# A change to a kernel

A Trainium2 kernel in Tile for eight cores. Each change is traced through the code before it is run; then its result is given, and at the end why.

## The inputs

From the reference program:

~~~python
kernel_name = 'mk_adaln_ffn_d1_seqx_r4_637a3e'
_drawn_inputs = setup_float32
def setup_float32(seed: int=0):
    np.random.seed(seed)
    _w = jnp.asarray
    def _rec_inputs():
        import jax
        import jax.numpy as jnp
        _rk = jax.random.key(0)
        x = -0.000125 + 0.9999 * jax.random.normal(jax.random.fold_in(_rk, 1), (32, 64, 256), jnp.float32)
        _lenS = 64 - jax.random.randint(jax.random.fold_in(_rk, 7), (32,), 0, max(1, 64 // 4) + 1, jnp.int32)
        _lenS2 = 64 - jax.random.randint(jax.random.fold_in(_rk, 8), (32,), 0, max(1, 64 // 4) + 1, jnp.int32)
        cond_1024 = jax.random.uniform(jax.random.fold_in(_rk, 11), (32, 256), jnp.float32, 0.0, 0.999927)
        return (x, cond_1024)
    x, cond_1024 = _rec_inputs()
    def _L0_cond_setup():
        import jax, jax.numpy as jnp
        import numpy as np
        DT = 0.001
        key = jax.random.key(0)
        k1, k2 = jax.random.split(key)
        inputs = jax.random.normal(k1, (16, 512, 256), dtype=jnp.float32)
        initial_state = jax.random.uniform(k2, (16, 256), dtype=jnp.float32)
        return {'inputs': inputs, 'initial_state': initial_state}
    _L0_cond_all = _L0_cond_setup()
    _L0_cond_in = {k: v for k, v in _L0_cond_all.items() if k in ()}
    del _L0_cond_all
    def _L0_ffn_setup():
        import jax, jax.numpy as jnp
        import numpy as np
        HID, FFN, E, K = (256, 1024, 8, 2)
        CAP_FACTOR = 1.25
        key = jax.random.key(0)
        k1, k2, k3, k4 = jax.random.split(key, 4)
        B, T = (4, 512)
        x = jax.random.normal(k1, (B, T, HID), dtype=jnp.float32)
        router_w = jax.random.normal(k2, (E, HID), dtype=jnp.float32) * 0.02
        w1 = jax.random.normal(k3, (E, HID, FFN), dtype=jnp.float32) * 0.02
        w2 = jax.random.normal(k4, (E, FFN, HID), dtype=jnp.float32) * 0.02
        return {'x': x, 'router_w': router_w, 'w1': w1, 'w2': w2}
    _L0_ffn_all = _L0_ffn_setup()
    _L0_ffn_in = {k: v for k, v in _L0_ffn_all.items() if k in ('router_w', 'w1', 'w2')}
    del _L0_ffn_all
    return {'x': x, 'cond_1024': cond_1024, 'L0_ffn_router_w': _L0_ffn_in['router_w'], 'L0_ffn_w1': _L0_ffn_in['w1'], 'L0_ffn_w2': _L0_ffn_in['w2']}
def setup_float32(seed=0):
    import zlib
    import numpy as np
    out = dict(_drawn_inputs(seed))
    spreads = {}
    factors = {}
    for name, (base, spread) in spreads.items():
        noise = np.random.default_rng([zlib.crc32(name.encode()), seed]).standard_normal(out[name].shape)
        drawn = base * np.exp(spread * noise) if base else spread * noise
        out[name] = jnp.asarray(drawn.astype(out[name].dtype))
    for name, factor in factors.items():
        out[name] = (out[name] * factor).astype(out[name].dtype)
    return out
def setup_inputs():
    return {k: jnp.asarray(v).astype(jnp.bfloat16) for k, v in setup_float32(0).items()}
~~~

## The kernel

This version passes the check below.

~~~python
import numpy as np
import ml_dtypes
import concourse.bass as bass
from concourse import mybir
BF = mybir.dt.bfloat16
F32 = mybir.dt.float32
I32 = mybir.dt.int32
I8 = mybir.dt.int8
U32 = mybir.dt.uint32
ALU = mybir.AluOpType
ACT = mybir.ActivationFunctionType
R = 8
E = 8
J = 16
H = 256
F = 1024
CAP = 640
FIX = float(2**24)
RATE = float(np.float32(0.001)) * FIX
def input_shard_spec():
    eight = ("core_a", "core_b", "hbm")
    return {
        "x": (eight, None, None),
        "cond_1024": (eight, None),
        "L0_ffn_w1": (eight, None, None),
        "L0_ffn_w2": (eight, None, None),
    }
def _constants():
    p = np.arange(128)
    ident = np.eye(128)
    tri = ((p[:, None] <= p[None, :]) & (p[:, None] // 64 == p[None, :] // 64))
    upper = p[:, None] <= p[None, :]
    ones = np.ones((128, 128))
    iota_e = np.tile(np.arange(8), (128, 4))
    iota_j = np.tile(np.arange(1, J + 1), (128, 8))
    return np.concatenate([tri, ident, upper, ones, iota_e, iota_j], 1).astype(ml_dtypes.bfloat16)
def kernel(tc, ins, outs):
    nc = tc.nc
    x, cond, rw = ins["x"], ins["cond_1024"], ins["L0_ffn_router_w"]
    w1, w2 = ins["L0_ffn_w1"], ins["L0_ffn_w2"]
    out = outs[0]
    G = [list(range(R))]
    V, A, P, T = nc.vector, nc.scalar, nc.gpsimd, nc.tensor
    ctab = nc.inline_tensor(_constants())
    r = np.arange(R)
    lower = (r[None, :] < r[:, None]).astype(ml_dtypes.bfloat16)
    mtab = nc.inline_tensor(np.repeat(lower[:, None, :], 128, 1).copy())
    with (
        tc.sbuf_pool(name="sb", bufs=1) as sb,
        tc.psum_pool(name="ps", bufs=1) as ps,
    ):
        xs = sb.tile([128, 2, H], BF, name="xs")
        cr = sb.tile([12, H], BF, name="cr")
        cst = sb.tile([128, 128 * 4 + 32 + 128], BF, name="cst")
        w1s = sb.tile([128, 2, F], BF, name="w1s")
        w2s = sb.tile([128, 8, H], BF, name="w2s")
        mask = sb.tile([128, R], BF, name="mask")
        nc.sync.dma_start(out=xs[:], in_=x.rearrange("(g b) t h -> (b t) g h", b=2))
        A.dma_start(out=cst[:], in_=ctab[:])
        nc.sync.dma_start(out=cr[0:4, :], in_=cond[:, :])
        A.dma_start(out=cr[4:12, :], in_=rw[:, :])
        nc.sync.dma_start(out=w1s[:], in_=w1[0].rearrange("(k p) f -> p k f", p=128))
        A.dma_start(out=w2s[:], in_=w2[0].rearrange("(k p) h -> p k h", p=128))
        pid = P.partition_id()
        P.dma_start(out=mask[:], in_=mtab[bass.ds(pid, 1)].rearrange("a p r -> (a p) r"))
        tri, ident, upper, ones = (cst[:, i * 128 : (i + 1) * 128] for i in range(4))
        iota_e = cst[:, 512:544].rearrange("p (g k e) -> p g k e", g=2, k=2)
        iota_j = cst[:, 544:672].rearrange("p (e j) -> p e j", e=8)
        xall = sb.tile([128, R, 2, H], BF, name="xall")
        call = sb.tile([128, R, 16], BF, name="call")
        xr = sb.tile([128, R, 2, J], BF, name="xr")
        sall = sb.tile([128, R, 256], BF, name="sall")
        yall = sb.tile([128, R, H], BF, name="yall")
        with tc.collective(
            replica_groups=G, shared_outs=[xall[:], call[:], xr[:], sall[:], yall[:]], sems=5
        ) as cc:
            rx = sb.tile([128, 2, H], BF, name="rx")
            V.tensor_scalar(out=rx[:], in0=xs[:], scalar1=0.0, scalar2=None, op0=ALU.max)
            cum = ps.tile([128, 2, 256], F32, name="cum")
            small = ps.tile([128, 512], F32, name="small")
            crt = small[:, 0:24].rearrange("p (k c) -> p k c", k=2)
            for k in range(2):
                T.matmul(crt[:, k, :], lhsT=cr[:, k * 128 : (k + 1) * 128], rhs=ident[0:12, 0:12], start=True, stop=True)
            init = sb.tile([128, 8], F32, name="init")
            c24 = sb.tile([128, 8, 65], I32, name="c24")
            rwt = sb.tile([128, 2, 9], BF, name="rwt")
            V.memset(rwt[:], 1.0)
            V.tensor_scalar(out=init[:].rearrange("p (k b) -> p k b", k=2), in0=crt[:, :, 0:4], scalar1=FIX, scalar2=None, op0=ALU.mult)
            V.tensor_scalar(out=c24[:, :, 0:1].rearrange("p (k b) o -> p k (b o)", k=2), in0=crt[:, :, 0:4], scalar1=FIX, scalar2=None, op0=ALU.mult)
            V.tensor_copy(rwt[:, :, 0:8], crt[:, :, 4:12])
            for k in range(2):
                for g in range(2):
                    T.matmul(cum[:, k, g * 128 : (g + 1) * 128], lhsT=rx[:, g, k * 128 : (k + 1) * 128], rhs=tri, start=True, stop=True)
            V.scalar_tensor_tensor(
                out=c24[:, :, 1:65],
                in0=cum[:].rearrange("p k (b t) -> p (k b) t", t=64),
                scalar=RATE,
                in1=init[:].unsqueeze(2).to_broadcast([128, 8, 64]),
                op0=ALU.mult,
                op1=ALU.add,
            )
            st = sb.tile([128, 2, 256], BF, name="st")
            c8 = c24[:].bitcast(I8).rearrange("p a (t q) -> p a t q", q=4)
            V.tensor_tensor(
                out=st[:].rearrange("p k (b t) -> p (k b) t", t=64),
                in0=c8[:, :, 1:65, 3],
                in1=c8[:, :, 0:64, 3],
                op=ALU.subtract,
            )
            lg = small[:, 32:50].rearrange("p (g e) -> p g e", g=2)
            for g in range(2):
                for k in range(2):
                    T.matmul(lg[:, g, :], lhsT=st[:, k, g * 128 : (g + 1) * 128], rhs=rwt[:, k, :], start=k == 0, stop=k == 1)
            stp = ps.tile([128, 2, 2, 128], BF, name="stp")
            stok = sb.tile([128, 2, H], BF, name="stok")
            for g in range(2):
                for k in range(2):
                    T.transpose(stp[:, g, k, :], st[:, k, g * 128 : (g + 1) * 128], ident)
            A.copy(stok[:], stp[:].rearrange("p g k h -> p g (k h)"))
            mx = sb.tile([128, 2, 8], F32, name="mx")
            mi = sb.tile([128, 2, 8], U32, name="mi")
            act = sb.tile([128, 2, 1], F32, name="act")
            oh = sb.tile([128, 2, 24], BF, name="oh")
            for g in range(2):
                V.max(mx[:, g, :], lg[:, g, 0:8])
            for g in range(2):
                V.max_index(mi[:, g, :], mx[:, g, :], lg[:, g, 0:8])
            V.tensor_scalar(out=act[:], in0=lg[:, :, 8:9], scalar1=0.0, scalar2=None, op0=ALU.is_gt)
            ohk = oh[:, :, 0:16].rearrange("p g (k e) -> p g k e", k=2)
            V.tensor_tensor(out=ohk, in0=iota_e, in1=mi[:, :, 0:2].unsqueeze(3).to_broadcast([128, 2, 2, 8]), op=ALU.is_equal)
            V.tensor_tensor(out=oh[:, :, 16:24], in0=oh[:, :, 0:8], in1=oh[:, :, 8:16], op=ALU.add)
            V.tensor_tensor(out=oh[:, :, 16:24], in0=oh[:, :, 16:24], in1=act[:].to_broadcast([128, 2, 8]), op=ALU.mult)
            pp = small[:, 64:112].rearrange("p (g c) -> p g c", g=2)
            T.matmul(pp[:, 0, :], lhsT=upper, rhs=oh[:, 0, :], start=True, stop=True)
            T.matmul(pp[:, 1, :], lhsT=ones, rhs=oh[:, 0, :], start=True, stop=False)
            T.matmul(pp[:, 1, :], lhsT=upper, rhs=oh[:, 1, :], start=False, stop=True)
            posm = sb.tile([128, 2, 8], F32, name="posm")
            V.tensor_tensor(out=posm[:], in0=pp[:, :, 16:24], in1=oh[:, :, 16:24], op=ALU.mult)
            d = sb.tile([128, 2, 8, J], BF, name="d")
            for g in range(2):
                V.tensor_tensor(out=d[:, g], in0=iota_j, in1=posm[:, g].unsqueeze(2).to_broadcast([128, 8, J]), op=ALU.is_equal)
            xt = ps.tile([128, 2, 8, J], F32, name="xt")
            for k in range(2):
                for g in range(2):
                    T.matmul(xt[:, k], lhsT=stok[:, g, k * 128 : (k + 1) * 128], rhs=d[:, g].rearrange("p e j -> p (e j)"), start=g == 0, stop=g == 1)
            xsend = sb.tile([128, 8, 2, J], BF, name="xsend")
            V.tensor_copy(xsend[:].rearrange("p e k j -> p k e j"), xt[:])
            cc.remote_dma_broadcast_einops(
                xr[:].rearrange("p r k j -> p r (k j)"), xsend[:].rearrange("p e k j -> p e (k j)"), remote_sem=cc.sems[2], rearrange="R p S f -> S p R f"
            )
            cnt = small[:, 128:144]
            for g in range(2):
                T.matmul(cnt, lhsT=ones, rhs=oh[:, g, 0:16], start=g == 0, stop=g == 1)
            cnts = sb.tile([128, 16], BF, name="cnts")
            V.tensor_copy(cnts[:], cnt)
            cc.remote_dma_broadcast_einops(call[:], cnts[:], remote_sem=cc.sems[1], repeat="R p c -> S p R c")
            cc.remote_dma_broadcast_einops(xall[:].rearrange("p r g h -> p r (g h)"), xs[:].rearrange("p g h -> p (g h)"), remote_sem=cc.sems[0], repeat="R p c -> S p R c")
            cc.wait_inc(cc.sems[2], 16, acquire=[xr[:]])
            cc.wait_inc(cc.sems[1], 16, acquire=[call[:]])
            cc.wait_inc(cc.sems[0], 16, acquire=[xall[:]])
            dm = sb.tile([128, 2, 1], F32, name="dm")
            V.tensor_tensor(out=dm[:], in0=mx[:, :, 0:1], in1=mx[:, :, 1:2], op=ALU.subtract)
            th = sb.tile([128, 2, 1], F32, name="th")
            A.activation(th[:], dm[:], ACT.Tanh, scale=500.0)
            gate = sb.tile([128, 2, 2], F32, name="gate")
            V.tensor_scalar(out=gate[:, :, 0:1], in0=th[:], scalar1=0.5, scalar2=0.5, op0=ALU.mult, op1=ALU.add)
            V.tensor_scalar(out=gate[:, :, 1:2], in0=th[:], scalar1=-0.5, scalar2=0.5, op0=ALU.mult, op1=ALU.add)
            og = sb.tile([128, 2, 16], F32, name="og")
            V.tensor_tensor(
                out=og[:].rearrange("p g (k e) -> p g k e", k=2), in0=ohk, in1=gate[:].unsqueeze(3).to_broadcast([128, 2, 2, 8]), op=ALU.mult
            )
            cm = sb.tile([128, 16, R], F32, name="cm")
            V.tensor_tensor(out=cm[:], in0=call[:].rearrange("p r c -> p c r"), in1=mask[:].unsqueeze(1).to_broadcast([128, 16, R]), op=ALU.mult)
            offs = sb.tile([128, 16, 1], F32, name="offs")
            V.reduce_sum(out=offs[:], in_=cm[:], axis=mybir.AxisListType.X)
            pg = sb.tile([128, 2, 16], F32, name="pg")
            V.tensor_tensor(out=pg[:], in0=pp[:, :, 0:16], in1=offs[:].rearrange("p c o -> p (o c)").unsqueeze(1).to_broadcast([128, 2, 16]), op=ALU.add)
            V.scalar_tensor_tensor(out=pg[:], in0=pg[:], scalar=float(CAP), in1=og[:], op0=ALU.is_le, op1=ALU.mult)
            gk = sb.tile([128, 2, 8], F32, name="gk")
            V.tensor_tensor(out=gk[:], in0=pg[:, :, 0:8], in1=pg[:, :, 8:16], op=ALU.add)
            dg = sb.tile([128, 2, 8, J], BF, name="dg")
            for g in range(2):
                V.tensor_tensor(out=dg[:, g], in0=d[:, g], in1=gk[:, g].unsqueeze(2).to_broadcast([128, 8, J]), op=ALU.mult)
            dgt = ps.tile([128, 2, 128], BF, name="dgt", tag="stp")
            for g in range(2):
                T.transpose(dgt[:, g, :], dg[:, g].rearrange("p e j -> p (e j)"), ident)
            ssend = sb.tile([128, 256], BF, name="ssend")
            V.tensor_copy(ssend[:], dgt[:].rearrange("p g t -> p (g t)"))
            cc.remote_dma_broadcast_einops(sall[:], ssend[:], remote_sem=cc.sems[3], repeat="R p c -> S p R c")
            cc.wait_inc(cc.sems[3], 16, acquire=[sall[:]])
            ht = sb.tile([128, 8, 128], BF, name="ht")
            for q in range(4):
                h1 = ps.tile([128, 2, 128], F32, name="h1", bufs=2)
                for f in range(2):
                    for k in range(2):
                        fo = (q * 2 + f) * 128
                        T.matmul(h1[:, f, :], lhsT=w1s[:, k, fo : fo + 128], rhs=xr[:, :, k, :], start=k == 0, stop=k == 1)
                A.activation(ht[:, q * 2 : q * 2 + 2, :], h1[:], ACT.Gelu, scale=1000.0)
            y = ps.tile([128, 512], F32, name="y", tag="yo", bufs=2)
            for f in range(8):
                T.matmul(y[:, 0:256], lhsT=ht[:, f, :], rhs=w2s[:, f, :], start=f == 0, stop=f == 7)
            ysend = sb.tile([128, H], BF, name="ysend")
            V.tensor_copy(ysend[:], y[:, 0:256])
            cc.remote_dma_broadcast_einops(yall[:], ysend[:], remote_sem=cc.sems[4], repeat="R (s j) h -> S (R j) s h", sizes={"j": J})
            cc.wait_inc(cc.sems[4], 16, acquire=[yall[:]])
        ov = out.rearrange("(s g b) t h -> (b t) s g h", s=R, g=2)
        for s in range(R):
            o = sb.tile([128, 2, H], BF, name="o", bufs=4)
            po = ps.tile([128, 2, H], F32, name="po", tag="yo", bufs=2)
            for g in range(2):
                T.matmul(po[:, g, :], lhsT=sall[:, s, g * 128 : (g + 1) * 128], rhs=yall[:, s, :], start=True, stop=True)
            V.tensor_tensor(out=o[:], in0=po[:], in1=xall[:, s], op=ALU.add)
            nc.sync.dma_start(out=ov[:, s], in_=o[:])
~~~

## The check

Each version is built for the chip and then run in the instruction-level simulator with its race detector on. The run must end, and the outputs must be finite and agree with the reference within bounds. A version can fail by a data race, a semaphore race, a deadlock, NaN or inf, wrong values, a read of memory that it has not written, or a refusal by the build. The simulator fills memory that was never written with NaN and refuses most reads of bytes that still belong to an earlier tile. Tile gives a tile its slot at its first write; tiles of one tag take their slots in the order in which the code first writes them, while other ready work may be reordered; a deadlock over slots is found when the kernel is built. The race detector takes semaphore waits and drains, with what follows from them, as order. Queue order serves between TensorE's matmuls and transposes, except in the row-tile case below; on another engine it does not order a compute instruction's write after an earlier compute instruction's read, whatever the distance. It also counts as data races, when nothing orders them, two engines on one PSUM bank and 32-partition quadrant, reads included; two matmuls from different row tiles of one tiling mode into one bank and quadrant; and two Pool instructions in which different Q7 cores both read or both write the same 16 partitions, the cores being counted from each operand's start partition. A wait on an engine's compute instruction covers its earlier compute instructions. Most reads of SBUF or PSUM bytes last written under another tensor's name are refused, padding included.

## Change 1, to the kernel above

~~~diff
--- before.py
+++ after.py
@@ -1,6 +1,7 @@
 import numpy as np
 import ml_dtypes
 import concourse.bass as bass
+from concourse.replica_groups import get_cc_xor_peer_info
 from concourse import mybir
 BF = mybir.dt.bfloat16
 F32 = mybir.dt.float32
@@ -201,8 +202,21 @@
                 T.matmul(y[:, 0:256], lhsT=ht[:, f, :], rhs=w2s[:, f, :], start=f == 0, stop=f == 7)
             ysend = sb.tile([128, H], BF, name="ysend")
             V.tensor_copy(ysend[:], y[:, 0:256])
-            cc.remote_dma_broadcast_einops(yall[:], ysend[:], remote_sem=cc.sems[4], repeat="R (s j) h -> S (R j) s h", sizes={"j": J})
-            cc.wait_inc(cc.sems[4], 16, acquire=[yall[:]])
+            for arm in tc.SwitchCoreId([mybir.EngineType.Pool], n=128):
+                me = arm.logical % 8
+                peer = get_cc_xor_peer_info(arm.logical, me)
+                mask_ = peer.peer_dma_mask
+                pieces = []
+                for s_ in range(8):
+                    dst = bass.Dst(yall[me * 16 : me * 16 + 16, s_, :], rid=peer.peer_routing_id, pnc=peer.peer_pid, write_sem=cc.sems[4].sem)
+                    pieces.append(([bass.Src(ysend[s_ * 16 : s_ * 16 + 16, :])], [dst]))
+                cc.remote_dma_fused([bass.RemoteDMATransfer(pieces=pieces, dma_engine_mask=mask_)])
+                if me == 0:
+                    tot = 0
+                    for r_ in range(8):
+                        mm = get_cc_xor_peer_info(arm.logical + r_, r_).peer_dma_mask
+                        tot += bin(mm).count("1")
+                    cc.wait_inc(cc.sems[4], tot, acquire=[yall[:]])
         ov = out.rearrange("(s g b) t h -> (b t) s g h", s=R, g=2)
         for s in range(R):
             o = sb.tile([128, 2, H], BF, name="o", bufs=4)
~~~

### Trace

1. The diff by hunks.
   - Hunk 1 adds an import, `get_cc_xor_peer_info`; no buffer is touched.
   - Hunk 2 removes `cc.remote_dma_broadcast_einops(yall[:], ysend[:], ...)` on `cc.sems[4]` and the unconditional `cc.wait_inc(cc.sems[4], 16, acquire=[yall[:]])`.
   - Hunk 2 adds a switch over 128 logical cores on Pool. Each arm sends 8 pieces from `ysend` into `yall[me * 16 : me * 16 + 16, s_, :]` at one peer, with `write_sem=cc.sems[4].sem`.
   - Hunk 2 also adds, under `if me == 0:`, a wait for `tot` on `cc.sems[4]` that acquires `yall`.
   - No tag, PSUM tile or SBUF size changes.

2. The removed transfer. `"R (s j) h -> S (R j) s h"` names sender R, and receiver S stands on the right only, so each sender R delivers all 128 rows of its `ysend` to every core S. On each S, rows `R*16 .. R*16+15` of `yall` come from R, for all eight s. Eight senders fill 8 x 16 = 128 partitions by 8 x 256 columns. The old wait of 16 on each core then comes out as two increments per sender. So before the change every core held a full `yall`.

3. The new index layout. With me = 0, piece s_ = 0 moves `ysend[0:16]` into `yall[0:16, 0, :]`, and s_ = 7 moves `ysend[112:128]` into `yall[0:16, 7, :]`. With me = 3, s_ = 4, `ysend[64:80]` goes to `yall[48:64, 4, :]`. With me = 7, s_ = 7, `ysend[112:128]` goes to `yall[112:128, 7, :]`. Each piece is [16, 256] bf16 on both sides, within bounds, partition on dim 0. No two senders share rows. At a given receiver the layout equals the old one, so placement closes cleanly.

4. Which receiver? The arm computes `me = arm.logical % 8` and `peer = get_cc_xor_peer_info(arm.logical, me)`. By its name the second argument is an xor distance. Logical 0: 0 xor 0 = 0. Logical 3: 3 xor 3 = 0. Logical 7: 7 xor 7 = 0. Logical 13: me = 5, 13 xor 5 = 8, the first core of its own eight. The `tot` loop agrees: on a core with me = 0 it asks for the masks of `(arm.logical + r_, r_)` with r_ from 0 to 7, which are just the eight senders aimed at that core. So all eight senders aim at core 0, and each `pieces` entry carries exactly one `dst`. There is no loop over receivers.

5. The count on core 0. Is `tot` the number of increments that arrive? It adds the set bits of each sender's `peer_dma_mask`, the mask also given to `RemoteDMATransfer`. If each engine in the mask signals once per fused transfer, the eight senders deliver `tot`. Whether eight pieces with one shared `write_sem` signal once per engine or once per piece lies in the unprinted builder, and the mask width too. On the printed lines the two sides are built from the same masks, so no fault is shown here.

6. The source on every core. `V.tensor_copy(ysend[:], y[:, 0:256])` writes all 128 partitions and 256 columns of `ysend` before the arm, under that name, and Tile orders a DMA reading it behind that copy. Remote writes into core 0's `yall` come after the collective declares it in `shared_outs`. No earlier instruction on core 0 reads or writes `yall`, so an early arrival from a fast peer overwrites nothing in use. This access is sound on core 0.

7. The wait on the other cores. Python evaluates `if me == 0:` per arm, so the arms for me = 1 .. 7 contain a send and no wait. Does such a core hang? It waits for nothing on `cc.sems[4]`, and nothing is due there, so no deadlock follows from these lines. The send itself has no dependence on a receipt of `yall`.

8. What cores 1 to 7 read next. After the collective every core runs `for s in range(R)` with `T.matmul(po[:, g, :], lhsT=sall[:, s, ...], rhs=yall[:, s, :], start=True, stop=True)`. This loop sits outside the switch and has no test on the core. For core 3: who writes its `yall[:, 0, :]`? Its only writer in the old code was the broadcast, now removed. Core 3's own transfer goes to core 0, and every other core's does too. Searching the remaining lines for `yall` gives the tile, the `shared_outs` list and this matmul. Nothing writes these bytes on core 3, for s = 0, 4 or 7 alike.

9. Could the bytes be harmless? `yall` is a tile of a `bufs=1` pool under its own tag, so it shares no slot with written data. The matmul contracts over all 128 partitions, so an unwritten row enters every sum, even where `sall` holds zero, since zero times NaN is NaN. `V.tensor_tensor(out=o[:], in0=po[:], in1=xall[:, s], ...)` would carry that into `o` and into the output on that core.

10. Other places. The PSUM tiles `y` and `po` keep tag `yo` with two buffers, unchanged. The Trainium skill says a completion semaphore is what orders a DMA's data before a reader; on core 0 the wait does that through `acquire=[yall[:]]`, while on the other seven cores there is neither data nor wait.

11. Weighing. The missing delivery on seven of eight cores holds on every schedule and does not hang anything before the read. It is met at the first `po` matmul on a core with me other than 0: a read of `yall` bytes never written, with NaN as what those bytes hold. The forecast is a refused read of unwritten memory, with NaN in the output as the near alternative. A pass would need only core 0 to be simulated or judged. The unseen peer helper and the per-piece increments are lesser doubts.

Verdict before the run: it reads memory that it has not written, or goes out of bounds (chance of passing: 10 in 100).

### Result

The version read memory that it had not written, or went out of bounds.

~~~text
concourse.bass_interp.WorkerFailure: Worker process crashed during simulation: 2 (exit code 1), 3 (exit code 1), 4 (exit code 1), 5 (exit code 1), 6 (exit code 1), 7 (exit code 1), 8 (exit code 1)
Worker 2 raised RuntimeError: Attempt to read data for sbuf tensor yall_121 (id: 16) accessed memory that's uninitialized
(The other workers' errors are in this exception's `raised`, and on stderr.)
~~~

## Trying a fix

Steps 4 and 8 found it: workers 2 to 8 refuse `yall_121` because every `get_cc_xor_peer_info(arm.logical, me)` send targets the first core. A repair needs all eight xor distances per sender, and a matching `tot` wait in every arm, since `if me == 0:` leaves seven without one.

~~~diff
--- before.py
+++ after.py
@@ -205,17 +205,16 @@
             for arm in tc.SwitchCoreId([mybir.EngineType.Pool], n=128):
                 me = arm.logical % 8
-                peer = get_cc_xor_peer_info(arm.logical, me)
-                mask_ = peer.peer_dma_mask
-                pieces = []
-                for s_ in range(8):
-                    dst = bass.Dst(yall[me * 16 : me * 16 + 16, s_, :], rid=peer.peer_routing_id, pnc=peer.peer_pid, write_sem=cc.sems[4].sem)
-                    pieces.append(([bass.Src(ysend[s_ * 16 : s_ * 16 + 16, :])], [dst]))
-                cc.remote_dma_fused([bass.RemoteDMATransfer(pieces=pieces, dma_engine_mask=mask_)])
-                if me == 0:
-                    tot = 0
-                    for r_ in range(8):
-                        mm = get_cc_xor_peer_info(arm.logical + r_, r_).peer_dma_mask
-                        tot += bin(mm).count("1")
-                    cc.wait_inc(cc.sems[4], tot, acquire=[yall[:]])
+                tot = 0
+                for r_ in range(8):
+                    peer = get_cc_xor_peer_info(arm.logical, r_)
+                    mask_ = peer.peer_dma_mask
+                    pieces = []
+                    for s_ in range(8):
+                        dst = bass.Dst(yall[me * 16 : me * 16 + 16, s_, :], rid=peer.peer_routing_id, pnc=peer.peer_pid, write_sem=cc.sems[4].sem)
+                        pieces.append(([bass.Src(ysend[s_ * 16 : s_ * 16 + 16, :])], [dst]))
+                    cc.remote_dma_fused([bass.RemoteDMATransfer(pieces=pieces, dma_engine_mask=mask_)])
+                    mm = get_cc_xor_peer_info(arm.logical ^ r_, r_).peer_dma_mask
+                    tot += bin(mm).count("1")
+                cc.wait_inc(cc.sems[4], tot, acquire=[yall[:]])
         ov = out.rearrange("(s g b) t h -> (b t) s g h", s=R, g=2)
         for s in range(R):
~~~

For r_ from 0 to 7 the xor reaches each core of the eight once, so each core receives all 128 rows of `yall`, and every arm declares the wait. The count uses the mask of sender `arm.logical ^ r_`. The main risk is whether eight pieces signal once per engine or once per piece; a limit on successive fused sends comes second. A pass is somewhat likelier than not. Chance of passing: 58 in 100.

The patched version passed the check.

The run confirms, in the simulator and not on a chip, that eight xor sends per core fill `yall`; this cures the fault and keeps the fused sends. That the helper's second argument is an xor distance was a guess at left-out lines. Only worker 2's refusal is printed. "leaves seven without one" is false of the reader: the join pads the arms that announce nothing. No run tested the moved wait alone.

## Why change 1 failed

The deciding rule is the check's: most reads of memory that was never written are refused, this matmul's among them. Before the change the broadcast named no receiver on its left side, so it pushed each sender's rows to every core, and that covered the unconditional matmul after it. The changed arms send every core's rows to the first core alone, so nothing writes `yall` on the other seven.

The count does not stop the reader. A reader after the join waits for the largest total over the arms, and the join pads the arms with none, so the matmul goes ahead onto unwritten bytes.

On a chip the failing version would matmul whatever SBUF held on those seven cores, so their `out` would be wrong; not run.

The trace in hindsight. The forecast was right, by the right cause. Steps 4 and 8 decided it.

Two steps are false on the wait. Step 7 says "It waits for nothing on `cc.sems[4]`", and step 10 says "there is neither data nor wait". The matmul after the join waits for the largest total over the arms, and the join pads the other seven up to it; only the data are missing.

Step 4 rested on the helper's name; the one worker missing from the crash list and the pass of the patched version fit it. Step 5 left open the increments per piece; the patched version keeps eight pieces per transfer and counts mask bits for eight senders, and its pass shows that this total is reached. Step 11's doubt whether only the first core is simulated is settled by the crashes of the others.

To carry over. When a broadcast to all cores becomes point-to-point sends, list for each receiving core who writes the buffer that unconditional later code reads; a padded semaphore count does not show that data came.
